# A change to a kernel

A Trainium2 kernel in Tile for eight cores. Each change is traced through the code before it is run; then its result is given, and at the end why.

## The inputs

From the reference program:

~~~python
kernel_name = 'mk_seq_preln_d2_jaxref_r8_01507e'
~~~

The reference program's inputs, by name, type and shape, before any split over the cores:

~~~text
L0_attn_x: bfloat16 [4, 512, 256]
L0_attn_Wq: bfloat16 [256, 2048]
L0_attn_bq: bfloat16 [2048]
L0_attn_Wk: bfloat16 [256, 2048]
L0_attn_bk: bfloat16 [2048]
L0_attn_Wv: bfloat16 [256, 2048]
L0_attn_bv: bfloat16 [2048]
L0_attn_Wo: bfloat16 [2048, 256]
L0_attn_bo: bfloat16 [256]
L0_ffn_w_router: bfloat16 [256, 8]
L0_ffn_w_fc: bfloat16 [8, 256, 256]
L0_ffn_w_proj: bfloat16 [8, 256, 256]
L1_attn_w_qkv: bfloat16 [256, 768]
L1_attn_w_out: bfloat16 [256, 256]
L1_ffn_gate_w: bfloat16 [256, 16]
L1_ffn_w1: bfloat16 [16, 256, 176]
L1_ffn_w3: bfloat16 [16, 256, 176]
L1_ffn_w2: bfloat16 [16, 176, 256]
~~~

## The kernel

This version passes the check below.

~~~python
from concourse import bass, mybir
from concourse.libnrt import CoreAddress, get_dma_mask_from_physical, logical_to_physical_core_id
BF = mybir.dt.bfloat16
F16 = mybir.dt.float16
F32 = mybir.dt.float32
ET = mybir.EngineType
AF = mybir.ActivationFunctionType
ALU = mybir.AluOpType
P = 128
AB = ("core_a", "core_b")
def input_shard_spec():
    return {
        "L0_attn_x": (AB, None, None),
        "L0_attn_Wk": (None, "hbm"),
        "L0_attn_bk": ("hbm",),
        "L0_attn_Wv": (None, "hbm"),
        "L0_attn_bv": ("hbm",),
        "L0_attn_Wo": ("hbm", None),
        "L1_attn_w_out": ("hbm", None),
    }
def route(arm, rank):
    base = arm.logical - arm.logical % 8
    me = logical_to_physical_core_id(arm.logical, 0)
    to = logical_to_physical_core_id(base + rank, 0)
    addr = CoreAddress.from_physical(to)
    return dict(pid=addr.pnc, routing_id=addr.rid, dma_engine_mask=get_dma_mask_from_physical(me, to))
class Kernel:
    def __init__(self, tc, ins, out):
        self.tc, self.nc, self.ins, self.out = tc, tc.nc, ins, out
    def run(self):
        tc = self.tc
        with (
            tc.sbuf_pool(name="const", bufs=1) as const,
            tc.sbuf_pool(name="work", bufs=2) as work,
            tc.psum_pool(name="psum", bufs=1) as psum,
        ):
            self.const, self.work, self.psum = const, work, psum
            with tc.manual_schedule():
                self.body()
    def ps(self, tag="p", dt=F32):
        n = {"a": 2, "p": 3, "o": 2, "t": 1}[tag]
        return self.psum.tile([P, 512 if dt == F32 else 1024], dt, name="ps_" + tag, tag=tag, bufs=n)
    def loads(self):
        nc, const, ins = self.nc, self.const, self.ins
        self.half = half = nc.partition_id() % 2
        c = lambda name, shape, dt=BF: const.tile(shape, dt, name=name)
        x = ins["L0_attn_x"]
        self.x_all = x_all = c("x_all", [P, 4, 256])
        xr = x[0].rearrange("(a p) c -> p a c", p=P)
        for a in range(2):
            nc.sync.dma_start(out=x_all[:, 2 * a:2 * a + 2, :], in_=xr[:, 2 * a:2 * a + 2, :])
        self.brow = brow = c("brow", [32, P])
        nc.scalar.dma_start(out=brow[0:16, :], in_=ins["L0_attn_bq"][:].rearrange("(s p) -> s p", p=P))
        nc.scalar.dma_start(out=brow[16:24, :], in_=ins["L0_attn_bk"][:].rearrange("(s p) -> s p", p=P))
        nc.scalar.dma_start(out=brow[24:32, :], in_=ins["L0_attn_bv"][:].rearrange("(s p) -> s p", p=P))
        self.wk = wk = c("wk", [P, 2, 1024])
        self.wv = wv = c("wv", [P, 2, 1024])
        self.wq = wq = c("wq", [P, 2, 2048])
        wqr = ins["L0_attn_Wq"][:, :].rearrange("(k p) n -> p k n", p=P)
        nc.sync.dma_start(out=wk[:], in_=ins["L0_attn_Wk"][:, :].rearrange("(k p) n -> p k n", p=P))
        for i in range(2):
            nc.sync.dma_start(out=wq[:, :, i * 1024:(i + 1) * 1024], in_=wqr[:, :, i * 1024:(i + 1) * 1024])
        nc.sync.dma_start(out=wv[:], in_=ins["L0_attn_Wv"][:, :].rearrange("(k p) n -> p k n", p=P))
        self.bo = bo = c("bo", [P, 256])
        nc.sync.dma_start(out=bo[:], in_=ins["L0_attn_bo"][:].unsqueeze(0).to_broadcast([P, 256]))
        self.wo = wo = c("wo", [P, 8, 256])
        nc.sync.dma_start(out=wo[:], in_=ins["L0_attn_Wo"][:, :].rearrange("(h p) n -> p h n", p=P))
        wr0b = c("wr0b", [P, 2, 8])
        nc.sync.dma_start(out=wr0b[:], in_=ins["L0_ffn_w_router"][:, :].rearrange("(k p) e -> p k e", p=P))
        wr1b = c("wr1b", [P, 2, 16])
        nc.sync.dma_start(out=wr1b[:], in_=ins["L1_ffn_gate_w"][:, :].rearrange("(k p) e -> p k e", p=P))
        self.wrb = {"wr0": wr0b, "wr1": wr1b}
        self.wfc = wfc = c("wfc", [P, 8, 2, 256])
        self.wpj = wpj = c("wpj", [P, 8, 2, 256])
        for e in range(0, 8, 4):
            nc.sync.dma_start(out=wfc[:, e:e + 4], in_=ins["L0_ffn_w_fc"][e:e + 4].rearrange("e (k p) d -> p e k d", p=P))
            nc.sync.dma_start(out=wpj[:, e:e + 4], in_=ins["L0_ffn_w_proj"][e:e + 4].rearrange("e (k p) d -> p e k d", p=P))
        self.wqkv = wqkv = c("wqkv", [P, 2, 3, P])
        w1src = ins["L1_attn_w_qkv"][:, :].rearrange("(k p) n -> p k n", p=P)
        for j in range(3):
            nc.sync.dma_start(out=wqkv[:, :, j, :], in_=w1src[:, :, bass.ds(half * 128 + j * 256, 128)])
        self.wout = wout = c("wout", [P, 256])
        nc.sync.dma_start(out=wout[:], in_=ins["L1_attn_w_out"][:, :])
        self.w1 = w1 = c("w1", [P, 2, 16, 176])
        self.w3 = w3 = c("w3", [P, 2, 16, 176])
        self.w2 = w2 = c("w2", [P, 22, 256])
        self.load_w13(0)
    def load_w13(self, part):
        nc, ins = self.nc, self.ins
        e = 8 * part
        if part:
            for w in (self.w1, self.w3):
                nc.gpsimd.memset(w[:, :, e, 0:1], 0.0)
        for k in range(2):
            for w, n in ((self.w1, "L1_ffn_w1"), (self.w3, "L1_ffn_w3")):
                nc.sync.dma_start(out=w[:, k, e:e + 8, :], in_=ins[n][e:e + 8].rearrange("e (k p) d -> k p e d", p=P)[k])
    def load_w2(self):
        nc, const, ins, w2 = self.nc, self.const, self.ins, self.w2
        nc.gpsimd.memset(w2[:, 0:22:11, 0:1], 0.0)
        w2r = ins["L1_ffn_w2"][:, :, :].rearrange("e i c -> (e i) c").rearrange("(g n t) c -> g n t c", g=2, t=11)
        for G in range(2):
            nc.sync.dma_start(out=w2[:, 11 * G:11 * G + 11, :], in_=w2r[G])
    def consts(self):
        nc, const = self.nc, self.const
        c = lambda name, shape, dt=BF: const.tile(shape, dt, name=name)
        nc.scalar.preload_act_table_set("exp_and_others")
        g = nc.gpsimd
        self.mhalf = mhalf = c("mhalf", [P, 4], F32)
        g.memset(mhalf[:], -0.5)
        self.ident = ident = c("ident", [P, P], F16)
        self.identb = identb = c("identb", [32, 32], BF)
        self.ident32 = ident32 = c("ident32", [P, P], F32)
        for t, n in ((ident, P), (identb, 32), (ident32, P)):
            g.memset(t[:], 1.0)
            g.affine_select(out=t[:], in_=t[:], pattern=[[-1, n]], compare_op=ALU.is_equal, fill=0.0, base=0, channel_multiplier=1)
        self.v = v = c("v", [P, 4, 8, 130], F16)
        g.memset(v[:, :, :, 128:130], 1.0)
        self.v1 = v1 = c("v1", [P, 4, 8, 18], F16)
        g.memset(v1[:], 1.0)
        self.warm = warm = c("warm", [P, 512], BF)
        g.memset(warm[:], 0.0)
    def late_consts(self):
        nc, const, g = self.nc, self.const, self.nc.gpsimd
        c = lambda name, shape, dt=BF: const.tile(shape, dt, name=name)
        self.sel = sel = c("sel", [16, 2 * P], F16)
        g.memset(sel[:], 0.5)
        g.affine_select(out=sel[:], in_=sel[:], pattern=[[1, 2 * P]], compare_op=ALU.is_ge, fill=0.0, base=0, channel_multiplier=-16)
        g.affine_select(out=sel[:], in_=sel[:], pattern=[[-1, 2 * P]], compare_op=ALU.is_ge, fill=0.0, base=15, channel_multiplier=16)
        self.xb = xb = c("xb", [P, 2, 256], F32)
        for j in range(2):
            g.tensor_tensor(out=xb[:, j:j + 1, :], in0=self.x_all[:, bass.ds(self.half + 2 * j, 1), :], in1=self.bo[:].unsqueeze(1), op=ALU.add)
    def stats(self, src, n=1):
        nc, work = self.nc, self.work
        n = len(src)
        st = work.tile([P, n, 6], F32, name="st", tag="st%d" % n)
        mv = work.tile([P, n, 2], F32, name="mv", tag="mv%d" % n)
        rs = work.tile([P, n], F32, name="rs", tag="rs%d" % n)
        for b in range(n):
            nc.vector.bn_stats(out=st[:, b, :], in_=src[b])
            nc.vector.bn_aggr(out=mv[:, b, :], in_=st[:, b, :])
        nc.vector.tensor_scalar(out=rs[:], in0=mv[:, :, 1], scalar1=1e-5, scalar2=None, op0=ALU.add)
        nc.gpsimd.tensor_tensor(out=rs[:], in0=rs[:], in1=self.mhalf[:, 0:n], op=ALU.pow)
        return mv, rs
    def norm(self, out, src, mv, rs, b=0):
        self.nc.vector.tensor_scalar(out=out, in0=src, scalar1=mv[:, b, 0:1], scalar2=rs[:, b:b + 1], op0=ALU.subtract, op1=ALU.mult)
    def send(self, dst, src_of, sem):
        tc, cc = self.tc, self.cc
        for arm in tc.SwitchCoreId([ET.Pool], n=128):
            r = arm.logical % 8
            cc.remote_dma(dst, src_of(1 - r % 2), remote_sem=sem, **route(arm, r ^ 1))
        cc.wait_inc(sem, 16, acquire=[dst])
    def start(self):
        nc, const, work = self.nc, self.const, self.work
        x_all = self.x_all
        for i in range(14):
            pw = self.ps("p")
            nc.tensor.matmul(pw[:], lhsT=self.warm[:, 0:P], rhs=self.warm[:], start=True, stop=True)
        mv, rs = self.stats([x_all[:, b, :] for b in range(4)])
        xn = const.tile([P, 4, 256], F16, name="xn0")
        for b in range(4):
            self.norm(xn[:, b, :], x_all[:, b, :], mv, rs, b)
        pb = self.ps("t", BF)
        nc.tensor.transpose(pb[:, 0:32], self.brow[:], self.identb[:])
        self.bT = bT = const.tile([P, 32], F32, name="bT")
        nc.scalar.copy(bT[:], pb[:, 0:32])
        self.xT = xT = const.tile([P, 2, 512], F16, name="xT")
        for k in range(2):
            pt = self.ps("o", F16)
            for b in range(4):
                nc.tensor.transpose(pt[:, b * P:(b + 1) * P], xn[:, b, k * P:(k + 1) * P], self.ident[:])
            (nc.vector.tensor_copy if k == 0 else nc.scalar.copy)(xT[:, k, :], pt[:, 0:512])
        self.xq = xq = const.tile([P, 2, 256], F16, name="xq")
        nc.vector.tensor_copy(xq[:], xT[:, :, bass.ds(self.half * 256, 256)])
        self.kT = const.tile([P, 8, 512], F16, name="kT")
        self.qT = const.tile([P, 8, 512], F16, name="qT")
        for h in range(0, 8, 2):
            self.proj_k(h, 0)
        qv = self.qT[:].rearrange("p h (t s) -> p h t s", s=16)
        for sp in range(8):
            ps = self.ps(("p", "a", "o")[sp % 3])
            for i in range(2):
                s = 2 * sp + i
                for k in range(2):
                    nc.tensor.matmul(ps[:, i * 256:(i + 1) * 256], lhsT=self.wq[:, k, s * P:(s + 1) * P], rhs=xq[:, k, :], start=k == 0, stop=k == 1)
            for i in range(2):
                s = 2 * sp + i
                src = ps[:, i * 256:(i + 1) * 256].rearrange("p (h t) -> p h t", h=8)
                if i == 0:
                    nc.vector.tensor_scalar(out=qv[:, :, :, s], in0=src, scalar1=bT[:, s:s + 1], scalar2=None, op0=ALU.add)
                else:
                    nc.scalar.activation(qv[:, :, :, s], src, AF.Identity, bias=bT[:, s:s + 1])
        for n in range(2):
            for tb in range(2):
                self.proj_v(tb, n)
    def proj_k(self, h, j):
        nc = self.nc
        ps = self.ps("p")
        tok = slice(j * 256, (j + 1) * 256)
        for i in range(2):
            for k in range(2):
                nc.tensor.matmul(ps[:, i * 256:(i + 1) * 256], lhsT=self.wk[:, k, (h + i) * P:(h + i + 1) * P], rhs=self.xT[:, k, tok], start=k == 0, stop=k == 1)
        nc.vector.tensor_scalar(out=self.kT[:, h, tok], in0=ps[:, 0:256], scalar1=self.bT[:, 16 + h:17 + h], scalar2=None, op0=ALU.add)
        nc.scalar.activation(self.kT[:, h + 1, tok], ps[:, 256:512], AF.Identity, bias=self.bT[:, 17 + h:18 + h])
    def proj_v(self, tb, n):
        nc = self.nc
        ps = self.ps("p")
        for k in range(2):
            nc.tensor.matmul(ps[:], lhsT=self.xT[:, k, tb * P:(tb + 1) * P], rhs=self.wv[:, k, n * 512:(n + 1) * 512], start=k == 0, stop=k == 1)
        dst = self.v[:, tb, n * 4:(n + 1) * 4, 0:128]
        src = ps[:].rearrange("p (h d) -> p h d", h=4)
        (nc.vector.tensor_copy if tb % 2 == 0 else nc.scalar.copy)(dst, src)
    COLS = (((0, 0, 0, 256), (1, 128, 256, 128)), ((0, 0, 0, 256), (1, 0, 256, 256), (2, 0, 512, 256), (3, 128, 768, 128)))
    def exps(self, j, mm, scale):
        nc, work = self.nc, self.work
        pt = work.tile([P, 896], BF, name="pT", tag="pT", bufs=6)
        cols = self.COLS[j]
        for g in range(0, len(cols), 2):
            ps = self.ps("a")
            c0 = cols[g][2]
            c = 0
            for kb, q0, off, n in cols[g:g + 2]:
                mm(ps[:, off - c0:off - c0 + n], kb, j * 256 + q0, n)
                c += n
            nc.scalar.activation(pt[:, c0:c0 + c], ps[:, 0:c], AF.Exp, scale=scale)
        d0 = 512 * j
        d = pt[:].rearrange("p (a b) -> p a b", b=P)[:, 4 * j:4 * j + 3:2, :]
        nc.gpsimd.affine_select(out=d, in_=d, pattern=[[0, 2], [1, P]], compare_op=ALU.is_ge, fill=0.0, base=0, channel_multiplier=-1)
        return pt
    def pcol(self, j, kb, qb):
        for b, q0, off, n in self.COLS[j]:
            if b == kb and qb * P >= q0:
                return off + qb * P - q0
        return None
    def att0(self, j):
        nc, const, work = self.nc, self.const, self.work
        outT = self.outT[j] = const.tile([P, 8, 256], F16, name="outT%d" % j)
        rec = const.tile([P, 8, 2], F32, name="rec0%d" % j)
        scale = 1.0 / float(P) ** 0.5
        pts, ons = {}, {}
        def s(h):
            def mm(out, kb, q0, n):
                nc.tensor.matmul(out, lhsT=self.kT[:, h, kb * P:(kb + 1) * P], rhs=self.qT[:, h, q0:q0 + n], start=True, stop=True)
            pts[h] = self.exps(j, mm, scale)
        def av(h):
            po = self.ps("o")
            pv = po[:, 0:258].rearrange("p (q d) -> p q d", q=2)
            for qb in range(2):
                kbs = [kb for kb in range(4) if self.pcol(j, kb, qb) is not None]
                for kb in kbs:
                    c = self.pcol(j, kb, qb)
                    nc.tensor.matmul(pv[:, qb, :], lhsT=pts[h][:, c:c + P], rhs=self.v[:, kb, h, 0:129], start=kb == 0, stop=kb == kbs[-1])
            nc.vector.reciprocal(rec[:, h, :], pv[:, :, 128])
            on = work.tile([P, 2, P], F16, name="on", tag="on", bufs=2)
            nc.vector.tensor_tensor(out=on[:], in0=pv[:, :, 0:128], in1=rec[:, h, :].unsqueeze(2).to_broadcast([P, 2, P]), op=ALU.mult)
            ons[h] = on
        def t(h):
            pt = self.ps("t", F16)
            for qb in range(2):
                nc.tensor.transpose(pt[:, qb * P:(qb + 1) * P], ons[h][:, qb, :], self.ident[:])
            nc.scalar.activation(outT[:, h, :], pt[:, 0:256], AF.Identity, bias=self.bT[:, 24 + h:25 + h])
        s(0)
        for h in range(8):
            if h + 1 < 8:
                s(h + 1)
            if j == 0:
                if h % 2 == 0:
                    self.proj_k(h, 1)
                else:
                    self.proj_v(2 + (h // 2) % 2, h // 4)
            av(h)
            if h:
                t(h - 1)
            yield
        t(7)
        yield
    def wo_stage(self, j):
        nc, const, work = self.nc, self.const, self.work
        outT = self.outT[j]
        part = const.tile([P, 2, 256], F32, name="part0%d" % j)
        ps = self.ps("p")
        for i in range(2):
            for h in range(8):
                nc.tensor.matmul(ps[:, i * 256:(i + 1) * 256], lhsT=outT[:, h, i * P:(i + 1) * P], rhs=self.wo[:, h, :], start=h == 0, stop=h == 7)
        nc.scalar.copy(part[:, 0, :], ps[:, 0:256])
        nc.vector.tensor_copy(part[:, 1, :], ps[:, 256:512])
        yield from self.reduce(part, self.xb[:, j:j + 1, :], self.r0[j], self.s_r0[j], "x2", j)
    def reduce(self, part, resid, rbuf, sem, name, j):
        nc, const = self.nc, self.const
        self.send(rbuf[:], lambda o: part[:, o, :], sem)
        if name == "x2" and j == 0:
            self.load_w13(1)
            self.load_w2()
        t = const.tile([P, 1, 256], F32, name=name + "t%d" % j)
        nc.vector.tensor_tensor(out=t[:], in0=part[:, bass.ds(self.half, 1), :], in1=resid, op=ALU.add)
        yield
        yield
        xo = const.tile([P, 256], F32, name=name + "_%d" % j)
        nc.vector.tensor_tensor(out=xo[:], in0=t[:, 0, :], in1=rbuf[:], op=ALU.add)
        self.xcur[j] = xo
        self.lnst[j] = self.stats([xo[:]])
        yield
    def ln_router(self, j, wr, E, pick):
        nc, work = self.nc, self.work
        xo = self.xcur[j]
        mv, rs = self.lnst[j]
        xn = work.tile([P, 256], F32, name="xn32", tag="xn32")
        self.norm(xn[:], xo[:], mv, rs)
        yield
        pt = self.ps("t")
        for k in range(2):
            nc.tensor.transpose(pt[:, k * P:(k + 1) * P], xn[:, pick(k)], self.ident32[:])
        xT = work.tile([P, 2, P], F16, name="xT16", tag="xT16")
        xT32 = work.tile([P, 2, P], F32, name="xT32", tag="xT32")
        nc.scalar.copy(xT[:].rearrange("p k t -> p (k t)"), pt[:, 0:256])
        nc.vector.tensor_copy(xT32[:].rearrange("p k t -> p (k t)"), pt[:, 0:256])
        self.xTc[j] = xT
        yield
        ps = self.ps("t")
        for k in range(2):
            nc.tensor.matmul(ps[:, 0:E], lhsT=xT32[:, k, :], rhs=wr[:, k, :], start=k == 0, stop=k == 1)
        tile = lambda n, w=E: work.tile([P, w], F32, name=n, tag=n + str(E))
        lg, m8, rep, nm, den, ex, w = tile("lg"), tile("m8", 8), tile("rep"), tile("nm", 1), tile("den", 1), tile("ex"), tile("wtok")
        v = nc.vector
        v.tensor_copy(lg[:], ps[:, 0:E])
        v.max(out=m8[:], in_=lg[:])
        v.tensor_scalar(out=nm[:], in0=m8[:, 0:1], scalar1=-1.0, scalar2=None, op0=ALU.mult)
        nc.scalar.activation(ex[:], lg[:], AF.Exp, bias=nm[:])
        nc.scalar.activation(den[:], m8[:, 1:2], AF.Exp, bias=nm[:])
        v.memset(m8[:, 2:8], 3.0e38)
        v.match_replace(out=rep[:], in_to_replace=m8[:], in_values=lg[:], imm_value=-3.0e38)
        v.tensor_tensor(out=rep[:], in0=rep[:], in1=lg[:], op=ALU.not_equal)
        v.tensor_scalar(out=den[:], in0=den[:], scalar1=1.0, scalar2=None, op0=ALU.add)
        v.reciprocal(den[:], den[:])
        v.scalar_tensor_tensor(out=w[:], in0=ex[:], scalar=den[:], in1=rep[:], op0=ALU.mult, op1=ALU.mult)
        self.wtok[j] = w
    def ffn0(self, j):
        nc, work, const = self.nc, self.work, self.const
        yield from self.ln_router(j, self.wr[0], 8, lambda k: slice(k * P, (k + 1) * P))
        xT, w = self.xTc[j], self.wtok[j]
        hs = {}
        self.acc = self.xcur[j]
        def up(e):
            ph = self.ps("p")
            for i in range(2):
                for d in range(2):
                    c = (2 * i + d) * P
                    for k in range(2):
                        nc.tensor.matmul(ph[:, c:c + P], lhsT=self.wfc[:, e + i, k, d * P:(d + 1) * P], rhs=xT[:, k, :], start=k == 0, stop=k == 1)
            r = work.tile([P, 512], BF, name="r", tag="r")
            nc.scalar.activation(r[:], ph[:], AF.Relu)
            h = work.tile([P, 2, 2, P], BF, name="h", tag="h")
            nc.vector.tensor_tensor(out=h[:].rearrange("p i d t -> p (i d t)"), in0=r[:], in1=r[:], op=ALU.mult)
            hs[e] = h
        def down(e):
            py = self.ps("p")
            for i in range(2):
                for d in range(2):
                    nc.tensor.matmul(py[:, i * 256:(i + 1) * 256], lhsT=hs[e][:, i, d, :], rhs=self.wpj[:, e + i, d, :], start=d == 0, stop=d == 1)
            for i in range(2):
                last = e + i == 7
                nxt = (const if last else work).tile([P, 256], F32, name="x3_%d" % j if last else "acc", **({} if last else dict(tag="acc")))
                nc.vector.scalar_tensor_tensor(out=nxt[:], in0=py[:, i * 256:(i + 1) * 256], scalar=w[:, e + i:e + i + 1], in1=self.acc[:], op0=ALU.mult, op1=ALU.add)
                self.acc = nxt
        up(0)
        yield
        for e in range(0, 8, 2):
            if e + 2 < 8:
                up(e + 2)
            down(e)
            yield
        self.xcur[j] = self.acc
        self.lnst[j] = self.stats([self.acc[:]])
        yield
    def l1_setup(self):
        nc, const = self.nc, self.const
        self.q1 = const.tile([P, 2, 512], F16, name="q1")
        self.k1 = const.tile([P, 512], F16, name="k1")
        self.wqe = wqe = const.tile([P, 2, 2, P], BF, name="wqe")
        nc.gpsimd.memset(wqe[:], 0.0)
        for eo in range(2):
            for k in range(2):
                pick = lambda t: t.rearrange("p (c i d) -> p c i d", c=4, i=2)[:, :, eo, :]
                nc.gpsimd.tensor_copy(pick(wqe[:, k, eo, :]), pick(self.wqkv[:, k, 0, :]))
    def qkv1(self, j, xt, hh):
        nc = self.nc
        ps = self.ps("p")
        for eo in range(2):
            for k in range(2):
                nc.tensor.matmul(ps[:, eo * P:(eo + 1) * P], lhsT=self.wqe[:, k, eo, :], rhs=xt[:, k, :], start=k == 0, stop=k == 1)
        for k in range(2):
            nc.tensor.matmul(ps[:, 256:384], lhsT=self.wqkv[:, k, 1, :], rhs=xt[:, k, :], start=k == 0, stop=k == 1)
        for k in range(2):
            nc.tensor.matmul(ps[:, 384:512], lhsT=xt[:, k, :], rhs=self.wqkv[:, k, 2, :], start=k == 0, stop=k == 1)
        tok = bass.ds(hh * P + j * 256, P)
        nc.vector.tensor_copy(self.q1[:, :, tok], ps[:, 0:256].rearrange("p (e t) -> p e t", e=2))
        nc.scalar.copy(self.k1[:, tok], ps[:, 256:384])
        nc.vector.tensor_copy(self.v1[:, bass.ds(hh + 2 * j, 1), :, 0:16], ps[:, 384:512].rearrange("p (o h d) -> p o h d", o=1, h=8))
    def att1(self, j):
        nc, const, work = self.nc, self.const, self.work
        mv, rs = self.lnst[j]
        xo = self.xcur[j]
        xn = work.tile([P, 256], F16, name="xn16", tag="xn16")
        self.norm(xn[:], xo[:], mv, rs)
        yield
        pt = self.ps("t", F16)
        for k in range(2):
            nc.tensor.transpose(pt[:, k * P:(k + 1) * P], xn[:, k * P:(k + 1) * P], self.ident[:])
        xT = const.tile([P, 2, P], F16, name="xT1%d" % j)
        nc.scalar.copy(xT[:].rearrange("p k t -> p (k t)"), pt[:, 0:256])
        self.send(self.xoth[j][:], lambda o: xT[:], self.s_x[j])
        yield
        self.qkv1(j, xT, self.half)
        yield
        self.qkv1(j, self.xoth[j], 1 - self.half)
        yield
        po = self.ps("o")
        pv = po[:, 0:272].rearrange("p (q h d) -> p q h d", q=2, h=8)
        rec = const.tile([P, 2, 8], F32, name="rec1%d" % j)
        pts = {}
        def s(h):
            c, eo = h // 2, h % 2
            row = slice(32 * c, 32 * c + 32)
            def mm(out, kb, q0, n):
                nc.tensor.matmul(out, lhsT=self.k1[row, kb * P:(kb + 1) * P], rhs=self.q1[row, eo, q0:q0 + n], start=True, stop=True, tile_position=(32 * c, 0))
            pts[h] = self.exps(j, mm, 0.25)
        def av(h):
            for qb in range(2):
                kbs = [kb for kb in range(4) if self.pcol(j, kb, qb) is not None]
                for kb in kbs:
                    c = self.pcol(j, kb, qb)
                    nc.tensor.matmul(pv[:, qb, h, :], lhsT=pts[h][:, c:c + P], rhs=self.v1[:, kb, h, 0:17], start=kb == 0, stop=kb == kbs[-1])
        s(0)
        s(1)
        yield
        for h in range(8):
            if h + 2 < 8:
                s(h + 2)
            av(h)
            yield
        nc.vector.reciprocal(rec[:], pv[:, :, :, 16])
        on = work.tile([P, 2, 8, 16], F16, name="on1", tag="on1")
        nc.vector.tensor_tensor(out=on[:], in0=pv[:, :, :, 0:16], in1=rec[:].unsqueeze(3).to_broadcast([P, 2, 8, 16]), op=ALU.mult)
        yield
        pt = self.ps("t", F16)
        for qb in range(2):
            nc.tensor.transpose(pt[:, qb * P:(qb + 1) * P], on[:, qb, :, :].rearrange("p h d -> p (h d)"), self.ident[:])
        oT = work.tile([P, 256], F16, name="oT", tag="oT")
        nc.scalar.copy(oT[:], pt[:, 0:256])
        yield
        part = const.tile([P, 2, 256], F32, name="part1%d" % j)
        ps = self.ps("p")
        for qb in range(2):
            nc.tensor.matmul(ps[:, qb * 256:(qb + 1) * 256], lhsT=oT[:, qb * P:(qb + 1) * P], rhs=self.wout[:], start=True, stop=True)
        nc.scalar.copy(part[:, 0, :], ps[:, 0:256])
        nc.vector.tensor_copy(part[:, 1, :], ps[:, 256:512])
        yield
        yield from self.reduce(part, self.xcur[j][:].unsqueeze(1), self.r1[j], self.s_r1[j], "x4", j)
    def ffn1(self, j):
        nc, work, const = self.nc, self.work, self.const
        x4 = self.xcur[j]
        yield from self.ln_router(j, self.wr[1], 16, lambda k: slice(k * P, (k + 1) * P))
        xT, w = self.xTc[j], self.wtok[j]
        us, hs = {}, {}
        w1f, w3f = (t[:].rearrange("p k e d -> p k (e d)") for t in (self.w1, self.w3))
        WB = work.tile([P, 2, P], BF, name="WB", tag="WB")
        def up(i):
            m = 2 * i
            pg = self.ps(self.ffn1_tags[j][i % len(self.ffn1_tags[j])])
            for q, wt in ((0, w1f), (1, w3f)):
                for a in range(2):
                    c = (2 * q + a) * P
                    G, t = divmod(m + a, 11)
                    for k in range(2):
                        nc.tensor.matmul(pg[:, c:c + P], lhsT=wt[:, k, 1408 * G + t:1408 * G + 1408:11], rhs=xT[:, k, :], start=k == 0, stop=k == 1)
            us[i] = pg
        def act(i):
            pg = us[i]
            t = work.tile([P, 256], F32, name="th", tag="th", bufs=3)
            nc.scalar.activation(t[:], pg[:, 0:256], AF.Tanh, scale=0.5)
            uw = work.tile([P, 256], BF, name="uw", tag="uw", bufs=3)
            wb = WB[:] if i == 5 else WB[:, i // 6:i // 6 + 1, :].to_broadcast([P, 2, P])
            nc.vector.tensor_tensor(out=uw[:].rearrange("p (a t) -> p a t", a=2), in0=pg[:, 256:512].rearrange("p (a t) -> p a t", a=2), in1=wb, op=ALU.mult)
            s = work.tile([P, 256], BF, name="si", tag="si", bufs=3)
            nc.vector.scalar_tensor_tensor(out=s[:], in0=t[:], scalar=1.0, in1=pg[:, 0:256], op0=ALU.add, op1=ALU.mult)
            h = work.tile([P, 256], BF, name="hh", tag="hh", bufs=4)
            nc.gpsimd.tensor_tensor(out=h[:], in0=s[:], in1=uw[:], op=ALU.mult)
            hs[i] = h
        wb16 = work.tile([P, 16], F16, name="wb16")
        nc.vector.tensor_copy(wb16[:], w[:])
        up(0)
        yield
        pw = self.ps("t", F16)
        nc.tensor.transpose(pw[0:16, 0:P], wb16[:], self.ident[:])
        wT = work.tile([16, P], F16, name="wT")
        nc.scalar.copy(wT[:], pw[0:16, 0:P])
        up(1)
        yield
        pb = self.ps("p")
        for G in range(2):
            nc.tensor.matmul(pb[:, G * P:(G + 1) * P], lhsT=self.sel[:, G * P:(G + 1) * P], rhs=wT[:], start=True, stop=True)
        nc.scalar.copy(WB[:].rearrange("p g t -> p (g t)"), pb[:, 0:256])
        act(0)
        yield
        act(1)
        py = self.ps("o")
        def down(i):
            for a in range(2):
                m = 2 * i + a
                nc.tensor.matmul(py[:, 0:256], lhsT=hs[i][:, a * P:(a + 1) * P], rhs=self.w2[:, m, :], start=m == 0, stop=m == 21)
        up(2)
        yield
        for i in range(2, 11):
            if i + 1 < 11:
                up(i + 1)
            act(i)
            down(i - 2)
            yield
        down(9)
        yield
        down(10)
        x5 = const.tile([P, 256], BF, name="x5_%d" % j)
        nc.vector.tensor_tensor(out=x5[:], in0=py[:, 0:256], in1=x4[:], op=ALU.add)
        inc = self.cc.remote_dma_broadcast_einops(self.gat[j][:], x5[:], remote_sem=self.s_g[j], repeat="R p f -> S p R f")
        self.cc.wait_inc(self.s_g[j], inc, acquire=[self.gat[j][:]])
        yield
        for q, eng in ((0, nc.sync), (1, nc.scalar if j else nc.sync)):
            dst = self.out[2 * q:2 * q + 2, j * 256:(j + 1) * 256, :].rearrange("b (f p) c -> p b f c", p=P)
            src = self.gat[j][:, 4 * q:4 * q + 4, :].rearrange("p (b f) c -> p b f c", b=2)
            for b in range(2):
                eng.dma_start(out=dst[:, b], in_=src[:, b])
        yield
    def body(self):
        nc, tc, const = self.nc, self.tc, self.const
        self.xcur, self.lnst, self.xTc, self.wtok, self.outT = {}, {}, {}, {}, {}
        self.ffn1_tags = (("p",), ("p", "a"))
        self.loads()
        self.consts()
        mk = lambda n, s, dt: [const.tile(s, dt, name="%s_%d" % (n, j)) for j in range(2)]
        self.r0, self.r1 = mk("r0", [P, 256], F32), mk("r1", [P, 256], F32)
        self.xoth = mk("xoth", [P, 2, P], F16)
        self.gat = mk("gat", [P, 8, 256], BF)
        bufs = [t[:] for ts in (self.r0, self.r1, self.xoth, self.gat) for t in ts]
        with tc.collective(replica_groups=[list(range(8))], shared_outs=bufs, sems=8) as cc:
            self.cc = cc
            s = cc.sems
            self.s_r0, self.s_x, self.s_r1, self.s_g = s[0:2], s[2:4], s[4:6], s[6:8]
            self.start()
            self.late_consts()
            self.wr = []
            for n, e, key in (("wr0", 8, "L0_ffn_w_router"), ("wr1", 16, "L1_ffn_gate_w")):
                t = const.tile([P, 2, e], F32, name=n)
                nc.gpsimd.tensor_copy(t[:], self.wrb[n][:])
                self.wr.append(t)
            self.l1_setup()
            for _ in self.att0(0):
                pass
            A = self.stream_a()
            B = self.stream_b()
            live = [A, B]
            while live:
                for g in list(live):
                    try:
                        next(g)
                    except StopIteration:
                        live.remove(g)
    def stream_a(self):
        yield from self.wo_stage(0)
        yield from self.ffn0(0)
        yield from self.att1(0)
        yield from self.ffn1(0)
    def stream_b(self):
        yield from self.att0(1)
        yield from self.wo_stage(1)
        yield from self.ffn0(1)
        yield from self.att1(1)
        yield from self.ffn1(1)
def kernel(tc, ins, outs):
    Kernel(tc, ins, outs[0]).run()
~~~

## The check

Each version is built for the chip and then run in the instruction-level simulator with its race detector on. The run must end, and the outputs must be finite and agree with the reference within bounds. A version can fail by a data race, a semaphore race, a deadlock, NaN or inf, wrong values, a read of memory that it has not written, or a refusal by the build. The simulator fills memory that was never written with NaN and refuses most reads of bytes that still belong to an earlier tile. Tile gives a tile its slot at its first write; tiles of one tag take their slots in the order in which the code first writes them, while other ready work may be reordered; a deadlock over slots is found when the kernel is built.

## Change 1, to the kernel above

~~~diff
--- before.py
+++ after.py
@@ -7,6 +7,7 @@
 AF = mybir.ActivationFunctionType
 ALU = mybir.AluOpType
 P = 128
+FORCE = P
 AB = ("core_a", "core_b")
 def input_shard_spec():
     return {
@@ -117,6 +118,8 @@
         g.memset(v[:, :, :, 128:130], 1.0)
         self.v1 = v1 = c("v1", [P, 4, 8, 18], F16)
         g.memset(v1[:], 1.0)
+        self.onecol = onecol = c("onecol", [P, 1])
+        g.memset(onecol[:], 1.0)
         self.warm = warm = c("warm", [P, 512], BF)
         g.memset(warm[:], 0.0)
     def late_consts(self):
@@ -231,10 +234,74 @@
             if b == kb and qb * P >= q0:
                 return off + qb * P - q0
         return None
+    def unsafe(self, rec):
+        nc, work = self.nc, self.work
+        lim = work.tile([P, 2], F32, name="lim", tag="lim")
+        good = work.tile([P, 1], BF, name="good", tag="good")
+        flag = work.tile([1, 1], mybir.dt.int32, name="flag", tag="flag")
+        nc.vector.tensor_reduce(out=lim[:, 0:1], in_=rec, axis=mybir.AxisListType.X, op=ALU.max)
+        nc.vector.tensor_reduce(out=lim[:, 1:2], in_=rec, axis=mybir.AxisListType.X, op=ALU.min)
+        nc.vector.tensor_scalar(out=lim[:, 0:1], in0=lim[:, 0:1], scalar1=1e30, scalar2=None, op0=ALU.is_lt)
+        nc.vector.scalar_tensor_tensor(out=good[:], in0=lim[:, 1:2], scalar=1e-30, in1=lim[:, 0:1], op0=ALU.is_gt, op1=ALU.mult)
+        ps = self.ps("t")
+        nc.tensor.matmul(ps[0:1, 0:1], lhsT=good[:], rhs=self.onecol[:], start=True, stop=True)
+        nc.vector.tensor_copy(flag[:], ps[0:1, 0:1])
+        return nc.values_load(flag[:], engines=(ET.PE, ET.Activation, ET.DVE, ET.Pool), min_val=0, max_val=P)
+    def exact(self, j, qb, scale, mm, vals, out, dst):
+        nc, work = self.nc, self.work
+        nk = 2 * j + qb + 1
+        ps = self.ps("a")
+        mm(ps[:, 0:nk * P], nk * P)
+        s = work.tile([P, 512], F32, name="xs", tag="xs", bufs=1)
+        nc.scalar.activation(s[:, 0:nk * P], ps[:, 0:nk * P], AF.Copy, scale=scale)
+        d = s[:, (nk - 1) * P:nk * P]
+        nc.gpsimd.affine_select(out=d, in_=d, pattern=[[-1, P]], compare_op=ALU.is_ge, fill=-3.0e38, base=0, channel_multiplier=1)
+        m = work.tile([P, 2], F32, name="xm", tag="xm", bufs=1)
+        nc.vector.tensor_reduce(out=m[:, 0:1], in_=s[:, 0:nk * P], axis=mybir.AxisListType.X, op=ALU.max)
+        nc.vector.tensor_scalar(out=m[:, 0:1], in0=m[:, 0:1], scalar1=-1.0, scalar2=None, op0=ALU.mult)
+        p = work.tile([P, 512], F16, name="xp", tag="xp", bufs=1)
+        nc.scalar.activation(p[:, 0:nk * P], s[:, 0:nk * P], AF.Exp, bias=m[:, 0:1], accum_out=m[:, 1:2])
+        nc.vector.reciprocal(m[:, 1:2], m[:, 1:2])
+        pt = self.ps("t", F16)
+        for kb in range(nk):
+            nc.tensor.transpose(pt[:, kb * P:(kb + 1) * P], p[:, kb * P:(kb + 1) * P], self.ident[:])
+        q = work.tile([P, 512], F16, name="xq", tag="xq", bufs=1)
+        nc.vector.tensor_copy(q[:, 0:nk * P], pt[:, 0:nk * P])
+        for kb in range(nk):
+            nc.tensor.matmul(out, lhsT=q[:, kb * P:(kb + 1) * P], rhs=vals(kb), start=kb == 0, stop=kb == nk - 1)
+        nc.vector.tensor_scalar(out=dst, in0=out, scalar1=m[:, 1:2], scalar2=None, op0=ALU.mult)
+    def exact0(self, j):
+        nc, work = self.nc, self.work
+        for h in range(8):
+            on = work.tile([P, 2, P], F16, name="xon", tag="xon", bufs=1)
+            for qb in range(2):
+                q0 = (2 * j + qb) * P
+                po = self.ps("a")
+                self.exact(j, qb, 1.0 / float(P) ** 0.5,
+                           lambda out, n: nc.tensor.matmul(out, lhsT=self.qT[:, h, q0:q0 + P], rhs=self.kT[:, h, 0:n], start=True, stop=True),
+                           lambda kb: self.v[:, kb, h, 0:128], po[:, 0:P], on[:, qb, :])
+            self.out_t(j, h, on)
+    def out_t(self, j, h, on):
+        nc = self.nc
+        pt = self.ps("t", F16)
+        for qb in range(2):
+            nc.tensor.transpose(pt[:, qb * P:(qb + 1) * P], on[:, qb, :], self.ident[:])
+        nc.scalar.activation(self.outT[j][:, h, :], pt[:, 0:256], AF.Identity, bias=self.bT[:, 24 + h:25 + h])
+    def exact1(self, j, on):
+        nc = self.nc
+        for h in range(8):
+            c, eo = h // 2, h % 2
+            row = slice(32 * c, 32 * c + 32)
+            for qb in range(2):
+                q0 = (2 * j + qb) * P
+                po = self.ps("a")
+                self.exact(j, qb, 0.25,
+                           lambda out, n: nc.tensor.matmul(out, lhsT=self.q1[row, eo, q0:q0 + P], rhs=self.k1[row, 0:n], start=True, stop=True, tile_position=(32 * c, 0)),
+                           lambda kb: self.v1[:, kb, h, 0:16], po[:, 0:16], on[:, qb, h, :])
     def att0(self, j):
         nc, const, work = self.nc, self.const, self.work
         outT = self.outT[j] = const.tile([P, 8, 256], F16, name="outT%d" % j)
-        rec = const.tile([P, 8, 2], F32, name="rec0%d" % j)
+        rec = self.rec[j] = const.tile([P, 8, 2], F32, name="rec0%d" % j)
         scale = 1.0 / float(P) ** 0.5
         pts, ons = {}, {}
         def s(h):
@@ -254,10 +321,7 @@
             nc.vector.tensor_tensor(out=on[:], in0=pv[:, :, 0:128], in1=rec[:, h, :].unsqueeze(2).to_broadcast([P, 2, P]), op=ALU.mult)
             ons[h] = on
         def t(h):
-            pt = self.ps("t", F16)
-            for qb in range(2):
-                nc.tensor.transpose(pt[:, qb * P:(qb + 1) * P], ons[h][:, qb, :], self.ident[:])
-            nc.scalar.activation(outT[:, h, :], pt[:, 0:256], AF.Identity, bias=self.bT[:, 24 + h:25 + h])
+            self.out_t(j, h, ons[h])
         s(0)
         for h in range(8):
             if h + 1 < 8:
@@ -274,15 +338,21 @@
         t(7)
         yield
     def wo_stage(self, j):
-        nc, const, work = self.nc, self.const, self.work
+        nc, tc, const, work = self.nc, self.tc, self.const, self.work
         outT = self.outT[j]
         part = const.tile([P, 2, 256], F32, name="part0%d" % j)
-        ps = self.ps("p")
-        for i in range(2):
-            for h in range(8):
-                nc.tensor.matmul(ps[:, i * 256:(i + 1) * 256], lhsT=outT[:, h, i * P:(i + 1) * P], rhs=self.wo[:, h, :], start=h == 0, stop=h == 7)
-        nc.scalar.copy(part[:, 0, :], ps[:, 0:256])
-        nc.vector.tensor_copy(part[:, 1, :], ps[:, 256:512])
+        def wo(tag):
+            ps = self.ps(tag)
+            for i in range(2):
+                for h in range(8):
+                    nc.tensor.matmul(ps[:, i * 256:(i + 1) * 256], lhsT=outT[:, h, i * P:(i + 1) * P], rhs=self.wo[:, h, :], start=h == 0, stop=h == 7)
+            nc.scalar.copy(part[:, 0, :], ps[:, 0:256])
+            nc.vector.tensor_copy(part[:, 1, :], ps[:, 256:512])
+        ok = self.unsafe(self.rec[j][:].rearrange("p h q -> p (h q)"))
+        wo("p")
+        with tc.If(ok < FORCE):
+            self.exact0(j)
+            wo("a")
         yield from self.reduce(part, self.xb[:, j:j + 1, :], self.r0[j], self.s_r0[j], "x2", j)
     def reduce(self, part, resid, rbuf, sem, name, j):
         nc, const = self.nc, self.const
@@ -338,7 +408,7 @@
         yield from self.ln_router(j, self.wr[0], 8, lambda k: slice(k * P, (k + 1) * P))
         xT, w = self.xTc[j], self.wtok[j]
         hs = {}
-        self.acc = self.xcur[j]
+        acc = [self.xcur[j]]
         def up(e):
             ph = self.ps("p")
             for i in range(2):
@@ -359,8 +429,8 @@
             for i in range(2):
                 last = e + i == 7
                 nxt = (const if last else work).tile([P, 256], F32, name="x3_%d" % j if last else "acc", **({} if last else dict(tag="acc")))
-                nc.vector.scalar_tensor_tensor(out=nxt[:], in0=py[:, i * 256:(i + 1) * 256], scalar=w[:, e + i:e + i + 1], in1=self.acc[:], op0=ALU.mult, op1=ALU.add)
-                self.acc = nxt
+                nc.vector.scalar_tensor_tensor(out=nxt[:], in0=py[:, i * 256:(i + 1) * 256], scalar=w[:, e + i:e + i + 1], in1=acc[0][:], op0=ALU.mult, op1=ALU.add)
+                acc[0] = nxt
         up(0)
         yield
         for e in range(0, 8, 2):
@@ -368,8 +438,8 @@
                 up(e + 2)
             down(e)
             yield
-        self.xcur[j] = self.acc
-        self.lnst[j] = self.stats([self.acc[:]])
+        self.xcur[j] = acc[0]
+        self.lnst[j] = self.stats([acc[0][:]])
         yield
     def l1_setup(self):
         nc, const = self.nc, self.const
@@ -396,7 +466,7 @@
         nc.scalar.copy(self.k1[:, tok], ps[:, 256:384])
         nc.vector.tensor_copy(self.v1[:, bass.ds(hh + 2 * j, 1), :, 0:16], ps[:, 384:512].rearrange("p (o h d) -> p o h d", o=1, h=8))
     def att1(self, j):
-        nc, const, work = self.nc, self.const, self.work
+        nc, tc, const, work = self.nc, self.tc, self.const, self.work
         mv, rs = self.lnst[j]
         xo = self.xcur[j]
         xn = work.tile([P, 256], F16, name="xn16", tag="xn16")
@@ -440,20 +510,29 @@
         nc.vector.reciprocal(rec[:], pv[:, :, :, 16])
         on = work.tile([P, 2, 8, 16], F16, name="on1", tag="on1")
         nc.vector.tensor_tensor(out=on[:], in0=pv[:, :, :, 0:16], in1=rec[:].unsqueeze(3).to_broadcast([P, 2, 8, 16]), op=ALU.mult)
-        yield
-        pt = self.ps("t", F16)
-        for qb in range(2):
-            nc.tensor.transpose(pt[:, qb * P:(qb + 1) * P], on[:, qb, :, :].rearrange("p h d -> p (h d)"), self.ident[:])
-        oT = work.tile([P, 256], F16, name="oT", tag="oT")
-        nc.scalar.copy(oT[:], pt[:, 0:256])
+        ok = self.unsafe(rec[:].rearrange("p q h -> p (q h)"))
         yield
         part = const.tile([P, 2, 256], F32, name="part1%d" % j)
-        ps = self.ps("p")
-        for qb in range(2):
-            nc.tensor.matmul(ps[:, qb * 256:(qb + 1) * 256], lhsT=oT[:, qb * P:(qb + 1) * P], rhs=self.wout[:], start=True, stop=True)
-        nc.scalar.copy(part[:, 0, :], ps[:, 0:256])
-        nc.vector.tensor_copy(part[:, 1, :], ps[:, 256:512])
-        yield
+        def tr():
+            pt = self.ps("t", F16)
+            for qb in range(2):
+                nc.tensor.transpose(pt[:, qb * P:(qb + 1) * P], on[:, qb, :, :].rearrange("p h d -> p (h d)"), self.ident[:])
+            oT = work.tile([P, 256], F16, name="oT", tag="oT")
+            nc.scalar.copy(oT[:], pt[:, 0:256])
+            return oT
+        def wout(oT, tag):
+            ps = self.ps(tag)
+            for qb in range(2):
+                nc.tensor.matmul(ps[:, qb * 256:(qb + 1) * 256], lhsT=oT[:, qb * P:(qb + 1) * P], rhs=self.wout[:], start=True, stop=True)
+            nc.scalar.copy(part[:, 0, :], ps[:, 0:256])
+            nc.vector.tensor_copy(part[:, 1, :], ps[:, 256:512])
+        oT = tr()
+        yield
+        wout(oT, "p")
+        yield
+        with tc.If(ok < FORCE):
+            self.exact1(j, on)
+            wout(tr(), "a")
         yield from self.reduce(part, self.xcur[j][:].unsqueeze(1), self.r1[j], self.s_r1[j], "x4", j)
     def ffn1(self, j):
         nc, work, const = self.nc, self.work, self.const
@@ -531,7 +610,7 @@
         yield
     def body(self):
         nc, tc, const = self.nc, self.tc, self.const
-        self.xcur, self.lnst, self.xTc, self.wtok, self.outT = {}, {}, {}, {}, {}
+        self.xcur, self.lnst, self.xTc, self.wtok, self.outT, self.rec = {}, {}, {}, {}, {}, {}
         self.ffn1_tags = (("p",), ("p", "a"))
         self.loads()
         self.consts()
~~~

### Trace

1. Diff in order.
- `FORCE = P`, so 128.
- `consts`: new const tile `onecol` [P,1] BF, memset on Pool.
- `unsafe`: work tiles `lim`, `good`, `flag`; one PSUM tile of tag "t"; a register load on PE, Activation, DVE and Pool.
- `exact`, `exact0`, `exact1`: work tags `xs`, `xm`, `xp`, `xq`, `xon` with bufs=1; PSUM tags "a" and "t".
- `out_t`: the old body of `t(h)` moved into a method.
- `att0`: `rec` is also kept in `self.rec[j]`.
- `wo_stage`: the `wo` helper, then a conditional redo.
- `ffn0`: `self.acc` becomes the local list `acc`.
- `att1`: helpers `tr` and `wout`, plus a conditional redo.
- `body`: `self.rec` is created.

2. Names. `self.rec` is created in `body` before any `att0`. `self.rec[0]` is written in `att0(0)`, which is exhausted before stream A starts. `self.rec[1]` is written in `att0(1)`, before `wo_stage(1)` in the same generator. `self.outT[j]` is assigned at the top of `att0`, before `out_t` reads it. `onecol` is written in `consts`, far ahead of the first `unsafe`. The closures over `on`, `part` and `rec` are bound before use.

3. Values through `unsafe`. For `att0`, `rec` is [P,8,2], viewed as [P,16]; all eight `reciprocal` calls write `rec[:, h, :]`, so all 16 columns are written. For `att1`, [P,2,8] is fully written by `nc.vector.reciprocal(rec[:], ...)`. The reduces fill both columns of `lim`. Column 0 becomes 1.0 when max < 1e30. `good` is (min > 1e-30) times that, so 1.0. The matmul has K=128, M=1, N=1 and sums 128 ones in fp32, giving exactly 128.0. `tensor_copy` to int32 gives 128, inside `max_val=P`. Then `ok < FORCE` is 128 < 128, false, provided the denominators are ordinary. Is a reciprocal outside those bounds plausible? Inputs are layer-normalised and the scores are scaled by 1/sqrt(128) or 0.25; a denominator above 1e30 needs a score near 69. The passing kernel exponentiates into BF without max subtraction and agrees with the reference. Even a taken branch computes the same attention, so it would still give right values if steps 6 and 7 hold.

4. Operand legality in `unsafe`. `good` and `onecol` are both BF, PSUM out is fp32, and the DVE reads PSUM and writes SBUF. No two PSUM inputs meet. The 1/0 values are exact in BF. `flag` is a [1,1] SBUF tile, fully written by the copy. The same-engine chain on `lim` is read-after-write on DVE, which the Trainium skill's VectorE page says the drain does not cover; these are tracked tiles with generated semaphores, so each read has a wait.

5. PSUM slots outside the branch. Tag "t" has one buffer. In `wo_stage(0)`, the last `out_t` tile of `t(7)` is read by its activation before `unsafe` writes its tile, and the flag copy releases it. Could the other stream hold "t" across a yield? `ln_router` allocates `pt` and finishes with it before its yield; `ps` goes through `v.tensor_copy(lg...)` with no yield between. `ffn1` transposes `pw` and copies it in one step. `att1` does likewise. Nothing holds "t" across a yield.

6. PSUM slots in the branch. Tag "a", two buffers. In `exact0`, `po` is requested first but first written late; `ps` is written first, slot x. It is read by the Copy activation and is then free. `po` takes slot y at the `vals` matmuls and ends with the final `tensor_scalar`. Trip two takes x then y again; sixteen trips never need a third. The `xq` and `xp` single buffers end within a trip: `xp` last read by transposes, `xq` by the value matmuls. `xon` is read by `out_t` before the next h writes it. `wo("a")` comes after. Might another stream hold "a"? Only `ffn1(1)` keeps "a" tiles over yields, and stream A passes its last branch, in `att1(0)`, before B reaches `ffn1(1)`; B starts nine yields behind. The `up` tiles of `ffn1(0)` use only "p", so B's branch in `att1(1)` finds "a" free. No slot cycle appears.

7. Shapes in the branch. `nk = 2*j+qb+1`, from 1 to 4. Score output is at most 512 fp32, exactly one bank. The transpose output is at most 512 F16 of 1024. Causal diagonal: pattern -1 over keys, channel multiplier 1, keeps key <= query in the last block. `d` ends at `nk*P`. `exact1` uses 32 rows with `tile_position=(32*c, 0)`, matching start partitions 0, 32, 64, 96. Query and key roles are swapped properly, since rows must be queries. Pool touches only the SBUF tile `s`. Accumulation goes to fp32 `m`. Values are 128 or 16 columns wide, and the bias for V is still added in `out_t`. These operands build and compute what is intended.

8. Does the branch break ordering of `part`? `wo("p")` writes `part` on ACT and DVE, and the conditional redo rewrites it; `reduce` then sends it. All are tracked accesses on one tile, with the branch as a unit. The send is emitted after the branch, so remote source bytes are not rewritten after sending. `on` in `att1` is read by `tr`, rewritten in the branch, then read again; `on1` has two buffers and only two allocations in total. `oT` has up to four allocations over two slots, each released by its `wout`.

9. Engines of the branch. The body issues on PE, ACT, DVE and Pool only, exactly the list given to `values_load`; there is no DMA, and SP has no work there. How the conditional treats SP, or its semaphores beside the pending remote waits, is not shown; the printed lines contain no contradiction. Each core sends to its peer before waiting on what it receives, and both cores emit the same order, so no cross-core cycle arises whichever way either core branches.

10. `acc` rewrite. `acc[0]` starts at `self.xcur[j]` and ends as x3; the list belongs to one generator, so interleaving cannot mix streams. The yield count in `att1` is unchanged: one after `unsafe`, one after `tr()`, one after `wout`. Interleaving therefore stays as before.

11. Space. New SBUF is about 2048+1024+1024+512 bytes plus small tiles, under 5 KiB. Const sums to near 130 KiB and work to a few tens, well below 208 KiB. PSUM stays at 2+3+2+1 = 8 banks.

12. Weighing. No certain fault was found. The riskiest new access is the four-engine read of `flag` followed by `with tc.If(ok < FORCE)` amid remote traffic; `nc.vector.tensor_copy(flag[:], ps[0:1, 0:1])` fills it and the engine list covers every engine in the body. The remaining risk is the builder's handling of the conditional. The forecast is a pass with the branch skipped.

Verdict before the run: it passes the check (chance of passing: 77 in 100).

### Result

The version passed the check.

## Why change 1 passed

A near version deadlocked:

~~~text
concourse.bass_interp.DeadlockException: Deadlock detected!
Tile ps_p_3438 (needed by I-3437, BassTileConditionalBlock from kernel.py::533) is waiting for a slot of tag 'p' of pool 'psum' (bufs=3); only 1 of that tag's slots is held (by ps_p_3418), but this control-flow block can't start until as many are free as its body uses.
If the tiles on a line above must be live at the same time, raise bufs= for their tag or give some of them another tag.
Core 0, ins I-3848, BassTileSwitchBlock from kernel.py::151 deadlocked waiting for instruction I-3846, InstTensorCopy from kernel.py::527 to complete in instruction I-3848
[cut]
~~~

From that version to this one (the hunks that bear on the fault; 3 others are left out):

~~~diff
--- before.py
+++ after.py
@@ -295,5 +295,5 @@
             for qb in range(2):
                 q0 = (2 * j + qb) * P
-                po = self.ps("p")
+                po = self.ps("a")
                 self.exact(j, qb, 0.25,
                            lambda out, n: nc.tensor.matmul(out, lhsT=self.q1[row, eo, q0:q0 + P], rhs=self.k1[row, 0:n], start=True, stop=True, tile_position=(32 * c, 0)),
@@ -521,6 +521,6 @@
             nc.scalar.copy(oT[:], pt[:, 0:256])
             return oT
-        def wout(oT):
-            ps = self.ps("p")
+        def wout(oT, tag):
+            ps = self.ps(tag)
             for qb in range(2):
                 nc.tensor.matmul(ps[:, qb * 256:(qb + 1) * 256], lhsT=oT[:, qb * P:(qb + 1) * P], rhs=self.wout[:], start=True, stop=True)
@@ -529,9 +529,9 @@
         oT = tr()
         yield
-        wout(oT)
+        wout(oT, "p")
         yield
         with tc.If(ok < FORCE):
             self.exact1(j, on)
-            wout(tr())
+            wout(tr(), "a")
         yield from self.reduce(part, self.xcur[j][:].unsqueeze(1), self.r1[j], self.s_r1[j], "x4", j)
     def ffn1(self, j):
~~~

The riskiest place is stream B's `with tc.If(ok < FORCE)` in `att1(1)`. The near version's message states the rule: a control-flow block cannot start until as many slots of a tag are free as its body uses.

Counting yields, both streams start together and B runs nine rounds behind. A meets its `att1` branch in round 28 and B in round 37. In round 37 A is in `ffn1(0)` at i = 2. It has just emitted `up(3)`, whose tile is read only by `act(3)` in round 38. `self.ffn1_tags = (("p",), ("p", "a"))` puts that tile under "p".

The near version's branch body took "p" for `po` and for `wout`. The message names one held "p" tile of three, and its line number falls on this `with tc.If`. The held tile is likely the one from `up(3)`; its readers are emitted after the block, and `tc.manual_schedule()` keeps each engine to the written order, so neither can proceed.

Here the body takes PSUM only from "a" and "t". `exps` finishes its "a" tiles before any yield, and only `ffn1(1)`, after B's last branch, carries "a" tiles across yields. No yield leaves "t" pending. So `po = self.ps("a")` and `wout(tr(), "a")` let the block start.

On a chip. No chip run of this version is shown, and a pass in the simulator leaves that open.

The trace in hindsight. The forecast was right. Step 6 decided it: it asks whether the other stream holds "a" over a yield, and closes this with the `up` tiles of `ffn1(0)` using only "p"; step 5 does the same for "t". It counted slots trip by trip, whereas the message shows that as many must be free on entry to the block as its body uses; its finding survives that.

Step 11 is false: "Const sums to near 130 KiB". The printed const tiles add up to about 154 KiB. With roughly 40 KiB of work tiles the total still stays below 208 KiB.

Step 9 left the builder's handling of SP and pending remote waits open, and step 12 ranked that riskiest; the pass settles it for the checker. That the branch was skipped in the run is not shown.

To carry over. When a conditional block is added between interleaved streams, count per pool tag the slots its whole body needs, and compare with what the other stream still holds at that round with readers emitted after the block.
